# A change to a kernel

A Trainium2 kernel in Tile for eight cores. Each change is traced through the code before it is run; then its result is given, and at the end why.

## The inputs

From the reference program:

~~~python
kernel_name = 'mk_adj_preln_d2_adj_r2_426c06'
_drawn_inputs = setup_float32
def setup_float32(seed: int=0):
    np.random.seed(seed)
    _w = jnp.asarray
    def _rec_inputs():
        import jax
        import jax.numpy as jnp
        _gk = jax.random.key(0)
        x = -0.000929 + 1 * jax.random.normal(jax.random.fold_in(_gk, 1), (8192, 64), jnp.float32)
        _a = jax.random.bernoulli(jax.random.fold_in(_gk, 2), 0.000244141, (8192, 8192))
        _a = jnp.logical_or(_a, jnp.eye(8192, dtype=bool))
        _af = _a.astype(jnp.float32)
        _af = _af * jax.random.uniform(jax.random.fold_in(_gk, 3), (8192, 8192), jnp.float32, 0.05, 1)
        adj = _af
        return (x, adj)
    x, adj = _rec_inputs()
    def _L0_gnn_setup():
        import jax, jax.numpy as jnp
        import numpy as np
        HOP = 2
        N = 8192
        HIDDEN = 64
        key = jax.random.key(0)
        k1, k2, k3 = jax.random.split(key, 3)
        user_embs = jax.random.normal(k1, (N, HIDDEN), dtype=jnp.float32)
        adj = jax.random.uniform(k2, (N, N), dtype=jnp.float32)
        limit = float(np.sqrt(6.0 / (2 * HIDDEN + HIDDEN)))
        W = jax.random.uniform(k3, (HOP, 2 * HIDDEN, HIDDEN), dtype=jnp.float32, minval=-limit, maxval=limit)
        return {'user_embs': user_embs, 'adj': adj, 'W': W}
    _L0_gnn_all = _L0_gnn_setup()
    _L0_gnn_in = {k: v for k, v in _L0_gnn_all.items() if k in ('W',)}
    del _L0_gnn_all
    def _L1_gnn_setup():
        import jax, jax.numpy as jnp
        import numpy as np
        N = 8192
        NFEAT = 64
        NHID = 64
        key = jax.random.key(0)
        k1, k2, k3, k4 = jax.random.split(key, 4)
        x = jax.random.normal(k1, (N, NFEAT), dtype=jnp.float32)
        adj_matrix = jax.random.uniform(k2, (N, N), dtype=jnp.float32)
        degree_norm = jax.random.uniform(k3, (N, 1), dtype=jnp.float32)
        W = jax.random.normal(k4, (NFEAT, NHID), dtype=jnp.float32) / np.sqrt(NFEAT)
        b = jnp.zeros((NHID,), dtype=jnp.float32)
        return {'x': x, 'adj_matrix': adj_matrix, 'degree_norm': degree_norm, 'W': W, 'b': b}
    _L1_gnn_all = _L1_gnn_setup()
    _L1_gnn_in = {k: v for k, v in _L1_gnn_all.items() if k in ('W', 'b')}
    del _L1_gnn_all
    return {'x': x, 'adj': adj, 'L0_gnn_W': _L0_gnn_in['W'], 'L1_gnn_W': _L1_gnn_in['W'], 'L1_gnn_b': _L1_gnn_in['b']}
def setup_float32(seed=0):
    import zlib
    import numpy as np
    out = dict(_drawn_inputs(seed))
    spreads = {'L1_gnn_b': (0.0, 0.1)}
    factors = {}
    for name, (base, spread) in spreads.items():
        noise = np.random.default_rng([zlib.crc32(name.encode()), seed]).standard_normal(out[name].shape)
        drawn = base * np.exp(spread * noise) if base else spread * noise
        out[name] = jnp.asarray(drawn.astype(out[name].dtype))
    for name, factor in factors.items():
        out[name] = (out[name] * factor).astype(out[name].dtype)
    return out
def setup_inputs():
    return {k: jnp.asarray(v).astype(jnp.bfloat16) for k, v in setup_float32(0).items()}
~~~

## The kernel

This version passes the check below.

~~~python
import concourse.bass as bass
import concourse.tile as tile
from concourse import mybir
from concourse.masks import make_identity
BF = mybir.dt.bfloat16
FP = mybir.dt.float32
ALU = mybir.AluOpType
ACT = mybir.ActivationFunctionType
ENG = mybir.EngineType
GROUPS = [list(range(8))]
EPS = 1e-5
def input_shard_spec():
    return {}
def kernel(tc, ins, outs):
    nc = tc.nc
    x, adj, W0, W1, bias = (ins[k] for k in ("x", "adj", "L0_gnn_W", "L1_gnn_W", "L1_gnn_b"))
    out = outs[0]
    pid_sp = nc.sync.partition_id()
    adj_v = adj[:, :].rearrange("(q i s) (b f) -> s b i q f", i=32, s=64, b=4)
    x_v = x[:, :].rearrange("(p s) f -> p s f", s=64)
    out_v = out[:, :].rearrange("(p r s) f -> p r s f", r=8, s=8)
    with (
        tc.sbuf_pool(name="const", bufs=1) as const,
        tc.sbuf_pool(name="big", bufs=1) as big,
        tc.sbuf_pool(name="stage", bufs=3) as stage,
        tc.sbuf_pool(name="work", bufs=2) as work,
        tc.psum_pool(name="hop", bufs=4) as hop,
        tc.psum_pool(name="misc", bufs=2) as misc,
    ):
        Y1 = const.tile([128, 8, 512], BF, name="Y1")
        Y2 = [const.tile([128, 8, 128], BF, name="Y2_%d" % i) for i in range(3)]
        Y2 += [const.tile([128, 8, 64], BF, name="Y2_%d" % i) for i in (3, 4)]
        H3 = [const.tile([128, 8, 128], BF, name="H3_%d" % i) for i in range(4)]
        dests = [Y1] + Y2 + H3
        xo = const.tile([128, 8, 64], BF, name="xo")
        nc.sync.dma_start(out=xo[:], in_=x_v[:, bass.ds(pid_sp * 8, 8), :])
        wl = const.tile([128, 5, 64], BF, name="wl")
        for hh in range(2):
            sl = slice(64 * hh, 64 * hh + 64)
            nc.gpsimd.dma_start(out=wl[sl, 0:4, :], in_=W0[:, :, :].rearrange("k (u f) m -> f (k u) m", f=64))
            nc.gpsimd.dma_start(out=wl[sl, 4, :], in_=W1[:, :])
        brow = const.tile([1, 2, 64], BF, name="brow")
        for hh in range(2):
            nc.gpsimd.dma_start(out=brow[:, hh, :], in_=bias[None, :])
        ident = const.tile([128, 128], BF, name="ident")
        make_identity(nc, ident[:])
        mhalf = const.tile([128, 8], FP, name="mhalf")
        nc.gpsimd.memset(mhalf[:], -0.5)
        ones = const.tile([128, 128], BF, name="ones")
        nc.gpsimd.memset(ones[:], 1.0)
        sel = const.tile([128, 128], FP, name="sel")
        nc.gpsimd.memset(sel[:], 0.0)
        nc.gpsimd.memset(sel[0:64, 0:64], 1.0 / 32)
        nc.gpsimd.memset(sel[64:128, 64:128], 1.0 / 32)
        BD = const.tile([128, 6, 128], BF, name="BD")
        nc.gpsimd.memset(BD[:], 0.0)
        for hh in range(2):
            sl = slice(64 * hh, 64 * hh + 64)
            nc.scalar.copy(BD[sl, 0:5, sl], wl[sl, :, :])
            nc.scalar.mul(BD[sl, 5, sl], wl[sl, 4, :], -1.0)
        W0T, W0B, W1T, W1B, WL, WNEG = (BD[:, k, :] for k in range(6))
        AT = big.tile([128, 32, 8, 256], BF, name="AT")
        AT32 = AT[:].bitcast(FP)
        with (
            tc.collective(replica_groups=GROUPS, shared_outs=[d[:] for d in dests], sems=len(dests) + 4) as cc,
            tc.manual_schedule(engines={ENG.PE, ENG.DVE}),
        ):
            sem_of = {id(d): s for d, s in zip(dests, cc.sems)}
            def exchange(dst, src, sem=None):
                if sem is None:
                    sem, dst = sem_of[id(dst)], dst[:]
                inc = cc.remote_dma_broadcast_einops(dst, src, remote_sem=sem, repeat="R p f -> S p R f")
                cc.wait_inc(sem, inc, acquire=[dst])
            def load_pair(s, u):
                st = stage.tile([128, 2, 2048], BF, tag="st", name="st")
                for b in range(4):
                    nc.sync.dma_start(
                        out=st[32 * b:32 * b + 32, :, :],
                        in_=adj_v[bass.ds(pid_sp * 8 + s, 1), b, :, 2 * u:2 * u + 2, :].rearrange("o i q f -> (o i) q f"),
                    )
                return st
            def transpose_q(st, s, u, v):
                g = (s % 2) * 4 + s // 2
                q = 2 * u + v
                nc.vector.transpose(
                    out=AT32[:, :, g, 32 * q:32 * q + 32],
                    in_=st[:, v, :].bitcast(FP).rearrange("p (j J) -> p J j", J=32),
                )
            deg = hop.tile([128, 512], FP, tag="deg", name="deg", bufs=1)
            def mask(t, k):
                mk = work.tile([128, 4, 2, 256], BF, tag="mk", name="mk")
                nc.vector.tensor_scalar(mk[:], AT[:, 4 * k:4 * k + 4, t::4, :], 0.0, None, ALU.not_equal)
                return mk
            deg_state = {"first": True}
            def deg_mm(mk, t, k):
                for jj in range(4):
                    for half in range(2):
                        for par in range(2):
                            c = 2 * half + par
                            nc.tensor.matmul(
                                deg[32 * c:32 * c + 32, 128 * t:128 * t + 128], ones[:, 0:32],
                                mk[:, jj, half, par::2],
                                start=(t == 0 and k == 0 and jj == 0), stop=(t == 3 and k == 7 and jj == 3),
                                skip_group_check=True,
                            )
            def hop_mm(pt, lhsT, J, par, t, halves=(0, 1), cols=(0, 128), start=False, stop=False):
                for half in halves:
                    nc.tensor.matmul(
                        pt[64 * half:64 * half + 64, cols[0]:cols[1]], lhsT,
                        AT[:, J, half * 4 + t, 2 * cols[0] + par:2 * cols[1]:2],
                        start=start, stop=stop, skip_group_check=True,
                    )
            def hop1(pt, t, halves=(0, 1), cols=(0, 128), stop=True):
                for s in range(64):
                    R, sp = s // 8, s % 8
                    hop_mm(pt, Y1[:, R, 64 * sp:64 * sp + 64], s // 2, s % 2, t, halves, cols, stop=(stop and s == 63))
            def hop23(pt, Y, slots, t, start=False, stop=False):
                n = len(slots)
                for R in range(8):
                    for z, sp in enumerate(slots):
                        s = 8 * R + sp
                        first = R == 0 and z == 0
                        last = R == 7 and z == n - 1
                        hop_mm(pt, Y[:, R, 64 * z:64 * z + 64], s // 2, s % 2, t, start=start and first, stop=stop and last)
            def layernorm_relu(src, n, hout):
                st6 = work.tile([128, n, 6], FP, tag="ln6_%d" % n, name="ln6")
                mv = work.tile([128, n, 2], FP, tag="lnmv_%d" % n, name="lnmv")
                for i in range(n):
                    nc.vector.bn_stats(st6[:, i, :], src[:, i, :])
                for i in range(n):
                    nc.vector.bn_aggr(mv[:, i, :], st6[:, i, :])
                ve = work.tile([128, n], FP, tag="lnve_%d" % n, name="lnve")
                nc.vector.tensor_scalar(ve[:], mv[:, :, 1], EPS, None, ALU.add)
                rs = work.tile([128, n], FP, tag="lnrs_%d" % n, name="lnrs")
                nc.gpsimd.tensor_tensor(rs[:], ve[:], mhalf[:, 0:n], ALU.pow)
                cen = work.tile([128, n, 64], FP, tag="lnc_%d" % n, name="lnc", bufs=2 if n == 2 else 1)
                for i in range(n):
                    nc.vector.tensor_scalar(cen[:, i, :], src[:, i, :], mv[:, i, 0:1], 0.0, ALU.subtract, ALU.max)
                for i in range(n):
                    nc.vector.tensor_scalar(hout[:, i, :], cen[:, i, :], rs[:, i:i + 1], None, ALU.mult)
            h0 = const.tile([128, 8, 64], BF, name="h0")
            layernorm_relu(xo, 8, h0)
            h0T = const.tile([128, 4, 128], BF, name="h0T")
            ps = misc.tile([128, 512], BF, tag="m", name="ps_t")
            for t in range(4):
                nc.tensor.transpose(ps[:, t * 128:(t + 1) * 128], h0[:, 2 * t:2 * t + 2, :], ident[:])
            nc.scalar.copy(h0T[:].rearrange("p a b -> p (a b)"), ps[:])
            ps = misc.tile([128, 512], FP, tag="m", name="ps_y")
            for t in range(4):
                nc.tensor.matmul(ps[:, t * 128:(t + 1) * 128], h0T[:, t, :], W0T, start=True, stop=True)
            y1 = const.tile([128, 512], BF, name="y1")
            nc.scalar.copy(y1[:], ps[:])
            exchange(Y1, y1[:])
            x1T = const.tile([128, 4, 128], BF, name="x1T")
            y2 = const.tile([128, 4, 128], BF, name="y2")
            pt2 = [hop.tile([128, 128], FP, tag="hop", name="hop2") for _ in range(4)]
            def residual1(t):
                pt = hop.tile([128, 128], FP, tag="hop1", name="hop1", bufs=1)
                nc.tensor.matmul(pt[:], W0B, h0T[:, t, :], start=True, stop=False, skip_group_check=True)
                return pt
            def finish1(pt, t, halves, dst):
                if halves == (0, 1):
                    nc.scalar.activation(x1T[:, t, :], pt[:], ACT.Tanh)
                    ps = misc.tile([128, 128], FP, tag="m", name="ps_y2")
                    nc.tensor.matmul(ps[:], x1T[:, t, :], W1T, start=True, stop=True)
                    nc.scalar.copy(y2[:, t, :], ps[:])
                    exchange(dst, y2[:, t, :])
                else:
                    h = halves[0]
                    sl = slice(64 * h, 64 * h + 64)
                    nc.scalar.activation(x1T[sl, t, :], pt[sl, :], ACT.Tanh)
                    ps = misc.tile([128, 64], FP, tag="m", name="ps_y2")
                    nc.tensor.matmul(ps[:], x1T[sl, t, :], BD[sl, 2, sl], start=True, stop=True)
                    nc.scalar.copy(y2[:, t, sl], ps[:])
                    exchange(dst, y2[:, t, sl])
            def hop2(tp, t, stop=False):
                slots = ((0, 1), (2, 3), (4, 5), (6,), (7,))[tp]
                hop23(pt2[t], Y2[tp], slots, t, start=(tp == 0), stop=stop)
            def load_group(t, mask_t=None):
                k = 0
                for s in (2 * t, 2 * t + 1):
                    for u in range(2):
                        st = load_pair(s, u)
                        for v in range(2):
                            transpose_q(st, s, u, v)
                            if mask_t is not None:
                                deg_mm(mask(mask_t, k), mask_t, k)
                                k += 1
            load_group(0)
            pt = residual1(0)
            hop1(pt, 0)
            finish1(pt, 0, (0, 1), Y2[0])
            load_group(1, 0)
            hop2(0, 0)
            pt = residual1(1)
            hop1(pt, 1)
            finish1(pt, 1, (0, 1), Y2[1])
            load_group(2, 1)
            hop2(0, 1)
            hop2(1, 0)
            hop2(1, 1)
            pt = residual1(2)
            hop1(pt, 2)
            finish1(pt, 2, (0, 1), Y2[2])
            for u in range(2):
                st = load_pair(6, u)
                for v in range(2):
                    transpose_q(st, 6, u, v)
            hop2(0, 2)
            hop2(1, 2)
            for t in range(3):
                hop2(2, t)
            pt = residual1(3)
            hop1(pt, 3, (0,))
            finish1(pt, 3, (0,), Y2[3])
            st = load_pair(7, 0)
            for v in range(2):
                transpose_q(st, 7, 0, v)
            hop1(pt, 3, (1,), (0, 64), stop=False)
            st = load_pair(7, 1)
            for v in range(2):
                transpose_q(st, 7, 1, v)
            for t in range(3):
                hop2(3, t)
            hop1(pt, 3, (1,), (64, 128))
            finish1(pt, 3, (1,), Y2[4])
            mks = []
            for t in range(3):
                hop2(t, 3)
            hop2(3, 3)
            for k in range(8):
                deg_mm(mask(2, k), 2, k)
            for t in range(4):
                nc.tensor.matmul(pt2[t][:], W1B, x1T[:, t, :], start=False, stop=False, skip_group_check=True)
            xn = const.tile([128, 8, 64], FP, name="xn")
            h3 = const.tile([128, 8, 64], BF, name="h3")
            for t in range(4):
                hop2(4, t, stop=True)
                x2T = work.tile([128, 128], BF, tag="x2T", name="x2T")
                nc.scalar.activation(x2T[:], pt2[t][:], ACT.Tanh)
                ps = misc.tile([128, 128], BF, tag="m", name="ps_x2")
                nc.tensor.transpose(ps[:], x2T[:], ident[:])
                sl = slice(2 * t, 2 * t + 2)
                nc.vector.tensor_tensor(xn[:, sl, :], ps[:].rearrange("p (a b) -> p a b", a=2), xo[:, sl, :], ALU.add)
                layernorm_relu(xn[:, sl, :], 2, h3[:, sl, :])
                exchange(H3[t], h3[:, sl, :].rearrange("p a b -> p (a b)"))
            pt3 = [hop.tile([128, 128], FP, tag="hop", name="hop3") for _ in range(4)]
            def hop3(tp, t, stop=False):
                hop23(pt3[t], H3[tp], (2 * tp, 2 * tp + 1), t, start=(tp == 0), stop=stop)
            for t in range(4):
                hop3(0, t)
            h3T = const.tile([128, 4, 128], BF, name="h3T")
            ps = misc.tile([128, 512], BF, tag="m", name="ps_t3")
            for t in range(4):
                nc.tensor.transpose(ps[:, t * 128:(t + 1) * 128], h3[:, 2 * t:2 * t + 2, :], ident[:])
            nc.scalar.copy(h3T[:].rearrange("p a b -> p (a b)"), ps[:])
            for t in range(4):
                hop3(1, t)
            for k in range(8):
                deg_mm(mask(3, k), 3, k)
            dpart = const.tile([128, 512], FP, name="dpart")
            nc.scalar.copy(dpart[:], deg[:])
            hop3(2, 0)
            hop3(2, 1)
            ps = misc.tile([128, 512], FP, tag="m", name="ps_d")
            nc.tensor.matmul(ps[:], sel[:], dpart[:], start=True, stop=True)
            dsc = const.tile([128, 512], FP, name="dsc")
            nc.vector.tensor_scalar(dsc[:], ps[:], 1.0, None, ALU.max)
            nc.vector.reciprocal(dsc[:], dsc[:])
            nc.scalar.sqrt(dsc[:], dsc[:])
            hop3(2, 2)
            hop3(2, 3)
            og = const.tile([128, 4, 128], BF, name="og")
            for t in range(4):
                hop3(3, t, stop=True)
                nb = work.tile([128, 128], BF, tag="nb", name="nb")
                nc.vector.tensor_tensor(nb[:], pt3[t][:], dsc[:, t * 128:(t + 1) * 128], ALU.mult)
                ps = misc.tile([128, 128], FP, tag="m", name="ps_o")
                nc.tensor.matmul(ps[:], ones[0:1, :], brow[:].rearrange("o a b -> o (a b)"), start=True, stop=False)
                nc.tensor.matmul(ps[:], h3T[:, t, :], WL, start=False, stop=False)
                nc.tensor.matmul(ps[:], nb[:], WNEG, start=False, stop=True)
                nc.vector.scalar_tensor_tensor(
                    og[:, t, :], ps[:], 0.0, xn[:, 2 * t:2 * t + 2, :].rearrange("p a b -> p (a b)"), ALU.max, ALU.add)
                G = Y1[:, :, 128 * t:128 * t + 128]
                exchange(G, og[:, t, :], cc.sems[len(dests) + t])
                nc.sync.dma_start(
                    out=out_v[:, :, 2 * t:2 * t + 2, :].rearrange("p r s f -> p r (s f)"), in_=G)
~~~

## The check

Each version is built for the chip and then run in the instruction-level simulator with its race detector on. The run must end, and the outputs must be finite and agree with the reference within bounds. A version can fail by a data race, a semaphore race, a deadlock, NaN or inf, wrong values, a read of memory that it has not written, or a refusal by the build. The simulator fills memory that was never written with NaN and refuses most reads of bytes that still belong to an earlier tile. Tile gives a tile its slot at its first write; tiles of one tag take their slots in the order in which the code first writes them, while other ready work may be reordered; a deadlock over slots is found when the kernel is built.

## Change 1, to the kernel above

~~~diff
--- before.py
+++ after.py
@@ -22,16 +22,18 @@
     with (
         tc.sbuf_pool(name="const", bufs=1) as const,
         tc.sbuf_pool(name="big", bufs=1) as big,
-        tc.sbuf_pool(name="stage", bufs=3) as stage,
         tc.sbuf_pool(name="work", bufs=2) as work,
         tc.psum_pool(name="hop", bufs=4) as hop,
         tc.psum_pool(name="misc", bufs=2) as misc,
     ):
         Y1 = const.tile([128, 8, 512], BF, name="Y1")
-        Y2 = [const.tile([128, 8, 128], BF, name="Y2_%d" % i) for i in range(3)]
-        Y2 += [const.tile([128, 8, 64], BF, name="Y2_%d" % i) for i in (3, 4)]
-        H3 = [const.tile([128, 8, 128], BF, name="H3_%d" % i) for i in range(4)]
-        dests = [Y1] + Y2 + H3
+        Y2 = [const.tile([128, 8, 64], BF, name="Y2_%d" % i) for i in range(8)]
+        stages = [const.tile([128, 2, 2048], BF, name="st_%d" % i) for i in range(3)]
+        nst = [0]
+        H3 = [stages[1][:].rearrange("p a b -> p (a b)")[:, 1024 * i:1024 * i + 1024].rearrange(
+            "p (r f) -> p r f", r=8) for i in range(4)]
+        G = stages[0][:].rearrange("p a b -> p (a b)").rearrange("p (r f) -> p r f", r=8)
+        dests = [Y1[:]] + [y[:] for y in Y2] + H3
         xo = const.tile([128, 8, 64], BF, name="xo")
         nc.sync.dma_start(out=xo[:], in_=x_v[:, bass.ds(pid_sp * 8, 8), :])
         wl = const.tile([128, 5, 64], BF, name="wl")
@@ -48,10 +50,16 @@
         nc.gpsimd.memset(mhalf[:], -0.5)
         ones = const.tile([128, 128], BF, name="ones")
         nc.gpsimd.memset(ones[:], 1.0)
-        sel = const.tile([128, 128], FP, name="sel")
+        sel = const.tile([128, 2], FP, name="sel")
         nc.gpsimd.memset(sel[:], 0.0)
-        nc.gpsimd.memset(sel[0:64, 0:64], 1.0 / 32)
-        nc.gpsimd.memset(sel[64:128, 64:128], 1.0 / 32)
+        nc.gpsimd.memset(sel[0:64, 0:1], 1.0 / 32)
+        nc.gpsimd.memset(sel[64:128, 1:2], 1.0 / 32)
+        identf = const.tile([128, 128], FP, name="identf")
+        make_identity(nc, identf[:])
+        rep = const.tile([8, 4, 128], FP, name="rep")
+        nc.gpsimd.tensor_copy(
+            rep[:].rearrange("k t (h f) -> k t h f", h=2),
+            identf[0:8, 0:8].rearrange("k (t h) -> k t h", h=2).unsqueeze(3).to_broadcast([8, 4, 2, 64]))
         BD = const.tile([128, 6, 128], BF, name="BD")
         nc.gpsimd.memset(BD[:], 0.0)
         for hh in range(2):
@@ -59,39 +67,37 @@
             nc.scalar.copy(BD[sl, 0:5, sl], wl[sl, :, :])
             nc.scalar.mul(BD[sl, 5, sl], wl[sl, 4, :], -1.0)
         W0T, W0B, W1T, W1B, WL, WNEG = (BD[:, k, :] for k in range(6))
-        AT = big.tile([128, 32, 8, 256], BF, name="AT")
+        AT = big.tile([128, 8, 32, 256], BF, name="AT")
         AT32 = AT[:].bitcast(FP)
         with (
-            tc.collective(replica_groups=GROUPS, shared_outs=[d[:] for d in dests], sems=len(dests) + 4) as cc,
+            tc.collective(replica_groups=GROUPS, shared_outs=dests + [G], sems=len(dests) + 4) as cc,
             tc.manual_schedule(engines={ENG.PE, ENG.DVE}),
         ):
-            sem_of = {id(d): s for d, s in zip(dests, cc.sems)}
-            def exchange(dst, src, sem=None):
-                if sem is None:
-                    sem, dst = sem_of[id(dst)], dst[:]
+            S_Y1, S_Y2, S_H3, S_G = cc.sems[0], cc.sems[1:9], cc.sems[9:13], cc.sems[13:17]
+            def exchange(dst, src, sem):
                 inc = cc.remote_dma_broadcast_einops(dst, src, remote_sem=sem, repeat="R p f -> S p R f")
                 cc.wait_inc(sem, inc, acquire=[dst])
-            def load_pair(s, u):
-                st = stage.tile([128, 2, 2048], BF, tag="st", name="st")
+            def load_transpose(s, u, w):
+                g = (s % 2) * 4 + s // 2
+                st = stages[nst[0] % 3]
+                nst[0] += 1
                 for b in range(4):
                     nc.sync.dma_start(
-                        out=st[32 * b:32 * b + 32, :, :],
-                        in_=adj_v[bass.ds(pid_sp * 8 + s, 1), b, :, 2 * u:2 * u + 2, :].rearrange("o i q f -> (o i) q f"),
+                        out=st[32 * b:32 * b + 32, 0:w, :],
+                        in_=adj_v[bass.ds(pid_sp * 8 + s, 1), b, :, u:u + w, :].rearrange("o i q f -> (o i) q f"),
                     )
-                return st
-            def transpose_q(st, s, u, v):
-                g = (s % 2) * 4 + s // 2
-                q = 2 * u + v
-                nc.vector.transpose(
-                    out=AT32[:, :, g, 32 * q:32 * q + 32],
-                    in_=st[:, v, :].bitcast(FP).rearrange("p (j J) -> p J j", J=32),
-                )
+                for v in range(w):
+                    nc.vector.transpose(
+                        out=AT32[:, g, :, 32 * (u + v):32 * (u + v) + 32],
+                        in_=st[:, v, :].bitcast(FP).rearrange("p (j J) -> p J j", J=32),
+                    )
+                    yield
             deg = hop.tile([128, 512], FP, tag="deg", name="deg", bufs=1)
             def mask(t, k):
-                mk = work.tile([128, 4, 2, 256], BF, tag="mk", name="mk")
-                nc.vector.tensor_scalar(mk[:], AT[:, 4 * k:4 * k + 4, t::4, :], 0.0, None, ALU.not_equal)
+                mk = work.tile([128, 2, 4, 256], BF, tag="mk", name="mk", bufs=3)
+                nc.vector.tensor_scalar(
+                    mk[:], AT[:, t::4, 4 * k:4 * k + 4, :], 0.0, None, ALU.not_equal)
                 return mk
-            deg_state = {"first": True}
             def deg_mm(mk, t, k):
                 for jj in range(4):
                     for half in range(2):
@@ -99,29 +105,22 @@
                             c = 2 * half + par
                             nc.tensor.matmul(
                                 deg[32 * c:32 * c + 32, 128 * t:128 * t + 128], ones[:, 0:32],
-                                mk[:, jj, half, par::2],
+                                mk[:, half, jj, par::2],
                                 start=(t == 0 and k == 0 and jj == 0), stop=(t == 3 and k == 7 and jj == 3),
                                 skip_group_check=True,
                             )
-            def hop_mm(pt, lhsT, J, par, t, halves=(0, 1), cols=(0, 128), start=False, stop=False):
-                for half in halves:
-                    nc.tensor.matmul(
-                        pt[64 * half:64 * half + 64, cols[0]:cols[1]], lhsT,
-                        AT[:, J, half * 4 + t, 2 * cols[0] + par:2 * cols[1]:2],
-                        start=start, stop=stop, skip_group_check=True,
-                    )
-            def hop1(pt, t, halves=(0, 1), cols=(0, 128), stop=True):
-                for s in range(64):
-                    R, sp = s // 8, s % 8
-                    hop_mm(pt, Y1[:, R, 64 * sp:64 * sp + 64], s // 2, s % 2, t, halves, cols, stop=(stop and s == 63))
             def hop23(pt, Y, slots, t, start=False, stop=False):
                 n = len(slots)
                 for R in range(8):
                     for z, sp in enumerate(slots):
                         s = 8 * R + sp
-                        first = R == 0 and z == 0
-                        last = R == 7 and z == n - 1
-                        hop_mm(pt, Y[:, R, 64 * z:64 * z + 64], s // 2, s % 2, t, start=start and first, stop=stop and last)
+                        for half in range(2):
+                            nc.tensor.matmul(
+                                pt[64 * half:64 * half + 64, 0:128], Y[:, R, 64 * z:64 * z + 64],
+                                AT[:, half * 4 + t, s // 2, s % 2::2],
+                                start=start and R == 0 and z == 0, stop=stop and R == 7 and z == n - 1,
+                                skip_group_check=True,
+                            )
             def layernorm_relu(src, n, hout):
                 st6 = work.tile([128, n, 6], FP, tag="ln6_%d" % n, name="ln6")
                 mv = work.tile([128, n, 2], FP, tag="lnmv_%d" % n, name="lnmv")
@@ -150,92 +149,73 @@
                 nc.tensor.matmul(ps[:, t * 128:(t + 1) * 128], h0T[:, t, :], W0T, start=True, stop=True)
             y1 = const.tile([128, 512], BF, name="y1")
             nc.scalar.copy(y1[:], ps[:])
-            exchange(Y1, y1[:])
+            exchange(Y1[:], y1[:], S_Y1)
+            x1 = const.tile([128, 4, 128], BF, name="x1")
+            nc.gpsimd.memset(x1[:], 0.0)
             x1T = const.tile([128, 4, 128], BF, name="x1T")
-            y2 = const.tile([128, 4, 128], BF, name="y2")
+            nc.gpsimd.memset(x1T[:], 0.0)
+            y2 = const.tile([128, 8, 64], BF, name="y2")
             pt2 = [hop.tile([128, 128], FP, tag="hop", name="hop2") for _ in range(4)]
-            def residual1(t):
-                pt = hop.tile([128, 128], FP, tag="hop1", name="hop1", bufs=1)
-                nc.tensor.matmul(pt[:], W0B, h0T[:, t, :], start=True, stop=False, skip_group_check=True)
-                return pt
-            def finish1(pt, t, halves, dst):
-                if halves == (0, 1):
-                    nc.scalar.activation(x1T[:, t, :], pt[:], ACT.Tanh)
-                    ps = misc.tile([128, 128], FP, tag="m", name="ps_y2")
-                    nc.tensor.matmul(ps[:], x1T[:, t, :], W1T, start=True, stop=True)
-                    nc.scalar.copy(y2[:, t, :], ps[:])
-                    exchange(dst, y2[:, t, :])
-                else:
-                    h = halves[0]
-                    sl = slice(64 * h, 64 * h + 64)
-                    nc.scalar.activation(x1T[sl, t, :], pt[sl, :], ACT.Tanh)
-                    ps = misc.tile([128, 64], FP, tag="m", name="ps_y2")
-                    nc.tensor.matmul(ps[:], x1T[sl, t, :], BD[sl, 2, sl], start=True, stop=True)
-                    nc.scalar.copy(y2[:, t, sl], ps[:])
-                    exchange(dst, y2[:, t, sl])
-            def hop2(tp, t, stop=False):
-                slots = ((0, 1), (2, 3), (4, 5), (6,), (7,))[tp]
-                hop23(pt2[t], Y2[tp], slots, t, start=(tp == 0), stop=stop)
-            def load_group(t, mask_t=None):
-                k = 0
-                for s in (2 * t, 2 * t + 1):
-                    for u in range(2):
-                        st = load_pair(s, u)
-                        for v in range(2):
-                            transpose_q(st, s, u, v)
-                            if mask_t is not None:
-                                deg_mm(mask(mask_t, k), mask_t, k)
-                                k += 1
-            load_group(0)
-            pt = residual1(0)
-            hop1(pt, 0)
-            finish1(pt, 0, (0, 1), Y2[0])
-            load_group(1, 0)
-            hop2(0, 0)
-            pt = residual1(1)
-            hop1(pt, 1)
-            finish1(pt, 1, (0, 1), Y2[1])
-            load_group(2, 1)
-            hop2(0, 1)
-            hop2(1, 0)
-            hop2(1, 1)
-            pt = residual1(2)
-            hop1(pt, 2)
-            finish1(pt, 2, (0, 1), Y2[2])
-            for u in range(2):
-                st = load_pair(6, u)
-                for v in range(2):
-                    transpose_q(st, 6, u, v)
-            hop2(0, 2)
-            hop2(1, 2)
+            def hop1(s):
+                t, half = s // 2, s % 2
+                sl = slice(64 * half, 64 * half + 64)
+                pt = hop.tile([128, 64], FP, tag="hop1", name="hop1", bufs=1)
+                nc.tensor.matmul(pt[:], h0T[:, t, :], BD[:, 1, sl], start=True, stop=False, skip_group_check=True)
+                for c in range(64):
+                    R, sp = c // 8, c % 8
+                    nc.tensor.matmul(
+                        pt[:], AT[:, half * 4 + t, c // 2, c % 2::2], Y1[:, R, 64 * sp:64 * sp + 64],
+                        start=False, stop=(c == 63), skip_group_check=True)
+                nc.scalar.activation(x1[:, t, sl], pt[:], ACT.Tanh)
+                ps = misc.tile([128, 128], BF, tag="m", name="ps_x1")
+                nc.tensor.transpose(ps[:], x1[:, t, :], ident[:])
+                nc.scalar.copy(x1T[sl, t, :], ps[sl, :])
+                ps = misc.tile([128, 64], FP, tag="m", name="ps_y2")
+                nc.tensor.matmul(ps[:], x1T[:, t, :], BD[:, 2, sl], start=True, stop=True)
+                nc.scalar.copy(y2[:, s, :], ps[:])
+                exchange(Y2[s][:], y2[:, s, :], S_Y2[s])
+            def hop2(sp, t, stop=False):
+                hop23(pt2[t], Y2[sp], (sp,), t, start=(sp == 0), stop=stop)
+            masks = [(t, k) for t in range(4) for k in range(8)]
+            made = []
+            def flush_masks(n=None):
+                for _ in range(len(made) if n is None else n):
+                    deg_mm(*made.pop(0))
+            def make_mask():
+                t, k = masks.pop(0)
+                made.append((mask(t, k), t, k))
+            done2 = set()
+            for s in range(8):
+                quota = 3 if 2 <= s <= 6 else 0
+                pieces = ((0, 2), (2, 2)) if s < 7 else ((0, 2), (2, 1), (3, 1))
+                for u, w in pieces:
+                    for _ in load_transpose(s, u, w):
+                        if quota and 2 * masks[0][0] + 1 < s:
+                            make_mask()
+                            quota -= 1
+                flush_masks()
+                hop1(s)
+                for t in range((s + 1) // 2):
+                    for sp in range(min(s, 7)):
+                        if (sp, t) not in done2 and s < 7:
+                            hop2(sp, t)
+                            done2.add((sp, t))
             for t in range(3):
-                hop2(2, t)
-            pt = residual1(3)
-            hop1(pt, 3, (0,))
-            finish1(pt, 3, (0,), Y2[3])
-            st = load_pair(7, 0)
-            for v in range(2):
-                transpose_q(st, 7, 0, v)
-            hop1(pt, 3, (1,), (0, 64), stop=False)
-            st = load_pair(7, 1)
-            for v in range(2):
-                transpose_q(st, 7, 1, v)
+                hop2(6, t)
+            for sp in range(4):
+                hop2(sp, 3)
             for t in range(3):
-                hop2(3, t)
-            hop1(pt, 3, (1,), (64, 128))
-            finish1(pt, 3, (1,), Y2[4])
-            mks = []
-            for t in range(3):
-                hop2(t, 3)
-            hop2(3, 3)
-            for k in range(8):
-                deg_mm(mask(2, k), 2, k)
-            for t in range(4):
                 nc.tensor.matmul(pt2[t][:], W1B, x1T[:, t, :], start=False, stop=False, skip_group_check=True)
             xn = const.tile([128, 8, 64], FP, name="xn")
             h3 = const.tile([128, 8, 64], BF, name="h3")
-            for t in range(4):
-                hop2(4, t, stop=True)
+            for _ in range(3):
+                make_mask()
+            for t in range(4):
+                if t == 3:
+                    for sp in range(4, 7):
+                        hop2(sp, 3)
+                    nc.tensor.matmul(pt2[3][:], W1B, x1T[:, 3, :], start=False, stop=False, skip_group_check=True)
+                hop2(7, t, stop=True)
                 x2T = work.tile([128, 128], BF, tag="x2T", name="x2T")
                 nc.scalar.activation(x2T[:], pt2[t][:], ACT.Tanh)
                 ps = misc.tile([128, 128], BF, tag="m", name="ps_x2")
@@ -243,33 +223,53 @@
                 sl = slice(2 * t, 2 * t + 2)
                 nc.vector.tensor_tensor(xn[:, sl, :], ps[:].rearrange("p (a b) -> p a b", a=2), xo[:, sl, :], ALU.add)
                 layernorm_relu(xn[:, sl, :], 2, h3[:, sl, :])
-                exchange(H3[t], h3[:, sl, :].rearrange("p a b -> p (a b)"))
+                exchange(H3[t], h3[:, sl, :].rearrange("p a b -> p (a b)"), S_H3[t])
+            flush_masks()
+            while masks:
+                for _ in range(min(3, len(masks))):
+                    make_mask()
+                if len(masks) > 6:
+                    flush_masks()
+                else:
+                    break
             pt3 = [hop.tile([128, 128], FP, tag="hop", name="hop3") for _ in range(4)]
             def hop3(tp, t, stop=False):
                 hop23(pt3[t], H3[tp], (2 * tp, 2 * tp + 1), t, start=(tp == 0), stop=stop)
             for t in range(4):
                 hop3(0, t)
+            flush_masks()
+            while masks:
+                for _ in range(min(3, len(masks))):
+                    make_mask()
+                flush_masks()
+            dpart = const.tile([128, 512], FP, name="dpart")
+            nc.scalar.copy(dpart[:], deg[:])
+            for t in range(4):
+                hop3(1, t)
+            dn = misc.tile([128, 8], FP, tag="m", name="ps_dn")
+            for t in range(4):
+                nc.tensor.matmul(dn[:, 2 * t:2 * t + 2], dpart[:, 128 * t:128 * t + 128], sel[:], start=True, stop=True)
+            dnat = const.tile([128, 8], FP, name="dnat")
+            nc.vector.tensor_scalar(dnat[:], dn[:], 1.0, None, ALU.max)
+            nc.gpsimd.tensor_tensor(dnat[:], dnat[:], mhalf[:], ALU.pow)
             h3T = const.tile([128, 4, 128], BF, name="h3T")
             ps = misc.tile([128, 512], BF, tag="m", name="ps_t3")
             for t in range(4):
                 nc.tensor.transpose(ps[:, t * 128:(t + 1) * 128], h3[:, 2 * t:2 * t + 2, :], ident[:])
             nc.scalar.copy(h3T[:].rearrange("p a b -> p (a b)"), ps[:])
-            for t in range(4):
-                hop3(1, t)
-            for k in range(8):
-                deg_mm(mask(3, k), 3, k)
-            dpart = const.tile([128, 512], FP, name="dpart")
-            nc.scalar.copy(dpart[:], deg[:])
             hop3(2, 0)
             hop3(2, 1)
-            ps = misc.tile([128, 512], FP, tag="m", name="ps_d")
-            nc.tensor.matmul(ps[:], sel[:], dpart[:], start=True, stop=True)
-            dsc = const.tile([128, 512], FP, name="dsc")
-            nc.vector.tensor_scalar(dsc[:], ps[:], 1.0, None, ALU.max)
-            nc.vector.reciprocal(dsc[:], dsc[:])
-            nc.scalar.sqrt(dsc[:], dsc[:])
+            dps = misc.tile([8, 128], FP, tag="m", name="ps_dt")
+            nc.tensor.transpose(dps[:], dnat[:], identf[:])
+            drow = const.tile([8, 128], FP, name="drow")
+            nc.scalar.copy(drow[:], dps[:])
             hop3(2, 2)
             hop3(2, 3)
+            drep = misc.tile([128, 512], FP, tag="m", name="ps_dr")
+            for t in range(4):
+                nc.tensor.matmul(drep[:, 128 * t:128 * t + 128], rep[:, t, :], drow[:], start=True, stop=True)
+            dsc = const.tile([128, 512], FP, name="dsc")
+            nc.scalar.copy(dsc[:], drep[:])
             og = const.tile([128, 4, 128], BF, name="og")
             for t in range(4):
                 hop3(3, t, stop=True)
@@ -281,7 +281,8 @@
                 nc.tensor.matmul(ps[:], nb[:], WNEG, start=False, stop=True)
                 nc.vector.scalar_tensor_tensor(
                     og[:, t, :], ps[:], 0.0, xn[:, 2 * t:2 * t + 2, :].rearrange("p a b -> p (a b)"), ALU.max, ALU.add)
-                G = Y1[:, :, 128 * t:128 * t + 128]
-                exchange(G, og[:, t, :], cc.sems[len(dests) + t])
-                nc.sync.dma_start(
-                    out=out_v[:, :, 2 * t:2 * t + 2, :].rearrange("p r s f -> p r (s f)"), in_=G)
+                exchange(G[:, :, 128 * t:128 * t + 128], og[:, t, :], S_G[t])
+                if t % 2 == 1:
+                    nc.sync.dma_start(
+                        out=out_v[:, :, 2 * t - 2:2 * t + 2, :].rearrange("p r s f -> p r (s f)"),
+                        in_=G[:, :, 128 * t - 128:128 * t + 128])
~~~

### Trace

1. The diff, hunk by hunk.
- Pools and buffers: the `stage` pool goes, and three `const` tiles `stages` replace it. Y2 becomes eight [128,8,64] tiles. `H3` becomes four views of `stages[1]`, and `G` a view of `stages[0]`.
- Constants: `sel` shrinks to [128,2]; `identf` and `rep` are new.
- AT becomes [128,8,32,256]. `shared_outs` has 14 entries and there are 17 sems. `exchange` takes its semaphore explicitly.
- `load_transpose` is a generator over pieces. `mk` is [128,2,4,256] with bufs=3. `hop23` absorbs `hop_mm`.
- `hop1(s)` works per slot with its output transposed, through the new `x1`; a loop over eight slots replaces the hand order.
- The tail has new mask batches and a new degree path: `dn`, `dnat`, `dps`, `drow`, `drep`.
- The output leaves from G in two DMAs.

2. Space, per partition. Const: Y1, Y2 and stages 40960; xo, wl, brow, ident, mhalf, ones 2464; sel 32, identf 512, rep 2048, BD 1536; six 1 KiB tiles (h0, h0T, y1, x1, x1T, y2) 6144; xn, h3, h3T, dpart, dsc, og 9216; dnat and drow 544. That is 63456. AT adds 131072, mk 12288, and the other work tiles 5056. The total is 211872 against about 208 KiB. The earlier version needs 448 bytes more, since H3's 8192 go away. PSUM stays at 4 + 1 + 1 + 2 = 8 banks. It fits.

3. Semaphore slices: `cc.sems[0]`, `[1:9]`, `[9:13]`, `[13:17]` out of 13 + 4 = 17. Each exchange has its own, waited on once, so no wait can be met by another exchange's increments.

4. Stage rotation. Slots 0 to 6 give two pieces each (n = 0..13); slot 7 gives three (n = 14, 15, 16), in stages 2, 0, 1. The w=1 pieces write `st[..., 0:1, :]`, and the transposes read only `v` = 0, so no stale half is read. Destination quarters `u + v` run 0,1,2,3 in both splits. A refill of a stage waits for its earlier transposes as an ordinary write after read on one tile.

5. Can a remote H3 write land in another core's `stages[1]` while that core still transposes from it? On core B the last reader is piece 16, slot 7, quarter 3. B's `hop1(7)` reads `AT[:, half * 4 + t, c // 2, c % 2::2]`, whose 128 columns span all four quarters, so it waits for that transpose. Only then come tanh, y2 and `exchange(Y2[s][:], y2[:, s, :], S_Y2[s])`. On core A, H3[0] needs `hop2(7, 0, stop=True)`, which reads Y2[7] rows from all eight R after `wait_inc`. Thus every A-to-B H3 write follows B's last stage read. B's load of piece 16 precedes that read. This closes for all four views: 4 × 1024 elements fill the 4096 exactly, without overlap.

6. The same question for G in `stages[0]`: its last use is piece 15, also before Y2[7], and `og` comes after `hop3(3, t)`, which needs H3[3] from everyone. The t=1 DMA reads columns 0:256 after the waits for t=0 and t=1; t=3 reads 256:512. The out slots 0:4 and 4:8 match. Later remote writes fall in disjoint columns.

7. AT indexing. `AT32[:, g, :, ...]` is [128,32,32], as is the input view; g = (s%2)*4 + s//2. Readers use `half * 4 + t`, and `t::4` picks t and t+4, hence slots 2t and 2t+1. `mk[:, half, jj, par::2]` matches the new mask order.

8. `hop1(s)` for s=3: t=1, half=1. The residual gives h0T[:,1,:]ᵀ times BD[:,1,64:128], whose upper rows are zero, so [128,64] is that slot's W0B term. The 64 matmuls add ATᵀ·Y1 with the stationary operand at step 2, which the Trainium skill allows within its column step range. One group lives in the bank: `start=True` on the residual, `stop` at c=63. For s=2 the other half of `x1` and `x1T` is read by the transpose and the W1 matmul; both were memset to 0, and BD's off block is zero, so nothing unwritten or non-finite enters. PSUM rows 64:128 are copied to x1T rows 64:128, the right partitions.

9. hop2 coverage and start flags. s=1 issues (0,0); s=2 issues (1,0); s=3 finishes t=0 through sp=2 and opens t=1 with sp=0; s=6 leaves sp 0..5 done for t 0..2. After the loop come sp 6 for t 0..2, sp 0..3 for t=3, then 4..6, and sp 7 last for all. Each t sees each sp once, with sp=0 first. The W1B term comes after sp=0 and before sp=7, when x1T holds both halves of its t.

10. Mask count. s=2..6 make 15: s=4 makes (0,6), (0,7), (1,0), and 2*1+1=3 < 4. Then 3 make 18, leaving 14. The first loop makes 3, 3 and 3: 11 and 8 flush, 5 breaks with three pending. After `hop3(0, t)` come 3 and 2, each flushed. That is 32, with at most three alive, equal to bufs=3. Could DVE wait on PE for a slot while PE waits on DVE? DVE's next masks wait for deg_mm behind `hop3(0, t)`, which needs only H3 and AT, both earlier on DVE. No cycle. `deg` starts at (0,0), first in the list, and stops at (3,7), last.

11. Degree path. dn[:,2t:2t+2] = dpartᵀ·sel: two quadrants of 32 equal rows per half, divided by 32, give the degree in column 2t+half. GpSimd's pow touches only SBUF tiles, `dnat` and `mhalf`. The transpose is fp32 in and out, giving [8,128]. `rep[k,t,(h f)]` = ident[k,2t+h], so `drep` puts row 2t+h on partitions 64h..64h+63, the layout of pt3. The rep copy has free dims 4, 2, 64 with a zero step on a source, within a 4-D pattern; `identf` is written just before. The four starts in `dn` and `drep` clear bits only, and nothing accumulates there, so the data stays, by the Trainium skill's PSUM page.

12. Tag `m` order near the end: dn, ps_t3, ps_dt, ps_dr, ps_o. dn is freed by the DVE max, ps_t3 by an ACT copy, ps_dt by `drow`, all before the next need on PE. pt3 takes pt2's banks after the tanh reads.

13. Cross-core progress: each hop2 at s uses sp < s, already sent by every core, and the extra exchanges create no new circular need. Whether `shared_outs` accepts views of tiles that are also written locally lies in unprinted builder code.

14. Weighing. No fault was found. The riskiest access is the remote H3 write over `stages[1]`, closed by `hop2(7, t, stop=True)` needing every core's Y2[7]. The remaining doubt is the collective's handling of those views and the narrow SBUF margin. The forecast is a pass.

Verdict before the run: it passes the check (chance of passing: 80 in 100).

### Result

The version passed the check.

## Why change 1 passed

A near version deadlocked:

~~~text
concourse.bass_interp.DeadlockException: Deadlock detected!
Tile mk_1612 (needed by I-1613, InstTensorScalarPtr from kernel.py::98) is waiting for a slot of tag 'mk' (without tag= or offset=, a tile's tag is its name) of pool 'work' (bufs=3); all of that tag's slots are held by mk_1606, mk_1608, mk_1610.
Tile ps_x2_1708 (needed by I-1709, InstMatmult from kernel.py::222) is waiting for a slot of tag 'm' of pool 'misc' (bufs=2); all of that tag's slots are held by ps_x2_1632, ps_x2_1670.
If the tiles on a line above must be live at the same time, raise bufs= for their tag or give some of them another tag.
[cut]
~~~

From that version to this one:

~~~diff
--- before.py
+++ after.py
@@ -194,4 +194,5 @@
                             make_mask()
                             quota -= 1
+                flush_masks()
                 hop1(s)
                 for t in range((s + 1) // 2):
@@ -200,5 +201,4 @@
                             hop2(sp, t)
                             done2.add((sp, t))
-                flush_masks()
             for t in range(3):
                 hop2(6, t)
@@ -209,5 +209,5 @@
             xn = const.tile([128, 8, 64], FP, name="xn")
             h3 = const.tile([128, 8, 64], BF, name="h3")
-            for _ in range(4):
+            for _ in range(3):
                 make_mask()
             for t in range(4):
@@ -227,7 +227,7 @@
             flush_masks()
             while masks:
-                for _ in range(min(4, len(masks))):
+                for _ in range(min(3, len(masks))):
                     make_mask()
-                if len(masks) > 8:
+                if len(masks) > 6:
                     flush_masks()
                 else:
@@ -240,5 +240,5 @@
             flush_masks()
             while masks:
-                for _ in range(min(4, len(masks))):
+                for _ in range(min(3, len(masks))):
                     make_mask()
                 flush_masks()
~~~

The easiest place to break is the batch of masks made just before the `hop2(7, t, stop=True)` loop. `mk` has `bufs=3`, and a mask's slot is freed only by its `deg_mm`, which for this batch comes in the `flush_masks()` after the loop. PE and DVE are under `tc.manual_schedule`, so each keeps the written order.

`for _ in range(3)` keeps it right. `made` is empty there, because the flush before `hop1(s)` emptied it and slot 7 makes no mask, so all three masks find slots. DVE goes on to the `xn` add, which reads `ps_x2` and frees it.

The near version had `range(4)`. Its message shows that fourth mask, mk_1612, waiting on mk_1606, mk_1608 and mk_1610. DVE stops there, ahead of its `xn` adds. ps_x2_1632 and ps_x2_1670 then stay held, so the third transpose, ps_x2_1708, finds neither of the two `misc` slots free. PE never reaches the flush behind the loop, and the cycle closes. The message gives the slots and the code gives the order. Tile found this while building, so no program reached a chip.

The rule comes from the code: where PE and DVE keep the written order, masks made before PE work that needs later DVE work, and whose `deg_mm` comes after that work, must not outnumber their slots.

The trace in hindsight. The forecast was right. Step 10 decided it with "at most three alive, equal to bufs=3": 15 + 3 + 9 + 3 + 2 = 32 recounts. It tested for a cycle only around `hop3(0, t)`, though, and never named the `ps_x2` slots that the batch before the `hop2(7, t)` loop would have blocked.

Step 8 is false in "which the Trainium skill allows within its column step range": that range, -1,023 to 1,024 elements, is a condition of Fast Weight Load, not a permission.

The 211872 bytes and the 448-byte difference recount. Step 13's "already sent by every core" holds only in program order: a faster core can reach `hop2` before a peer has sent, and its reads of that `Y2` tile then wait for the count announced by `cc.wait_inc`. Step 13 also left builder code open; the pass settles, for this checker, that `shared_outs` takes those views and that the space fits.

To carry over. When a kernel with a fixed engine order makes several tiles ahead of their readers, compare the batch with `bufs`, and check whether the engine that must free a slot first needs something queued behind the blocked write.
